# A change to a kernel

A Trainium2 kernel in raw Bass. Each change is traced through the code before it is run; then its result is given, and at the end why.

## The inputs

From the reference program:

~~~python
kernel_name = 'mk_gnn_resnorm_d2_gnn_r8_6a9ec3'
~~~

The reference program's inputs, by name, type and shape:

~~~text
x: float32 [6250, 128]
src: int32 [100000]
dst: int32 [100000]
edge_attr_2: float32 [100000, 2]
edge_attr_8: float32 [100000, 8]
L0_gnn_Wq: float32 [128, 128]
L0_gnn_bq: float32 [128]
L0_gnn_Wk: float32 [128, 128]
L0_gnn_bk: float32 [128]
L0_gnn_Wv: float32 [128, 128]
L0_gnn_bv: float32 [128]
L0_gnn_Wo: float32 [128, 128]
L0_gnn_bo: float32 [128]
L1_gnn_eW1: float32 [258, 128]
L1_gnn_eb1: float32 [128]
L1_gnn_eW2: float32 [128, 128]
L1_gnn_eb2: float32 [128]
L1_gnn_nW1: float32 [256, 128]
L1_gnn_nb1: float32 [128]
L1_gnn_nW2: float32 [128, 128]
L1_gnn_nb2: float32 [128]
~~~

## The kernel

This version passes the check below. Parts that the changes do not touch are left out, as marked.

~~~python
from contextlib import ExitStack
import concourse.bass as bass
from concourse import mybir
ALU = mybir.AluOpType
ACT = mybir.ActivationFunctionType
AX_X = mybir.AxisListType.X
F32 = mybir.dt.float32
BF16 = mybir.dt.bfloat16
I32 = mybir.dt.int32
P = 128
N = 6250
E = 100000
F = 128
H = 8
D = F // H
NW = -(-N // P)
NP = NW * P
LAST = N - (NW - 1) * P
ET = 784
LASTE = E - (P - 1) * ET
G = 4
NT = -(-(E // P + NW) // (2 * G)) * 2 * G
SLOTS = NT * P
PAIRS = NT // (2 * G)
R = 16
C_ATTR, C_DST, C_SL, C_ID = 8, 10, 11, 12
WC = NW + 1
NOSLOT = float(1 << 27)
CHUNKS = P // H
CT = NT // CHUNKS
LINE = CT * P
ACC = 4
AROWS = NP + P
ZC = 10
BIG = float(2 ** 100)
EPS = 1e-5
MARK = 1.1
# ... lines 38 to 43 stand in the diff
    return [stack.enter_context(nc.semaphore(n)) for n in names.split()]
class Epoch(ExitStack):
    def __init__(self):
        super().__init__()
        self.taken = []
    def enter_context(self, context):
        got = super().enter_context(context)
        self.taken.append(got)
        return got
def wait_count(eng, sem, count):
    if not isinstance(count, int) or count > 0:
        eng.wait_ge(sem, count)
def constants(c):
    nc, k = c.nc, c.stack
    sb = lambda n, s, d: k.enter_context(nc.sbuf_tensor(n, s, d))
    c.iota = sb("iota", [P, P], F32)
    c.iotab = sb("iota_by_tile", [P, P, PG], BF16)
    c.ident = sb("ident", [P, P], F32)
    c.identb = sb("identb", [P, P], BF16)
    c.tri = sb("tri", [P, P], BF16)
    c.ones = sb("ones", [P, P], BF16)
    c.win = {"src": sb("win_src", [1, NT], I32)}
    c.trash = sb("trash_row", [P, 1], F32)
    c.mark = sb("lane_mark", [P, 1], F32)
    c.unmark = sb("lane_unmark", [P, 1], F32)
    c.two = sb("two_marks", [P, G], F32)
    (s_set, s_lane) = semaphores(nc, c.sems, "const_set lane_number")
    with ExitStack() as t:
        ii = t.enter_context(nc.sbuf_tensor("iota_int", [P, P], I32))
        li = t.enter_context(nc.sbuf_tensor("lane_int", [P, 1], I32))
        lf = t.enter_context(nc.sbuf_tensor("lane_float", [P, 1], F32))
        with nc.Block() as block:
            @block.gpsimd
            def _(pool):
# ... lines 78 to 101 left out
def split_table(c, name):
    nc = c.nc
    s_part, s_rest = semaphores(nc, c.sems, f"{name}_part {name}_rest")
# ... lines 105 to 118 left out
def load_edges(c, a, e):
    nc = c.nc
    s_def, s_ids, s_win, s_lane = semaphores(nc, c.sems, "defaults_set ids_in window_of lane_of")
    c.s_rfill, c.s_azero = semaphores(nc, c.stack, "records_filled sums_zeroed")
    s_zero, s_rcopy = semaphores(nc, c.sems, "fill_zeroed record_parts")
    e.s_in, e.s_tail = semaphores(nc, c.stack, "edges_in tails_set")
# ... lines 125 to 172 left out
def each_pair(eng, step, lead=0, lag=0):
# ... lines 174 to 176 left out
    with eng.Fori(2, IT // 2 - 2) as i:
        for b in range(2):
            step(i, b)
    for i in range(IT // 2 - 2, IT // 2 + lag):
        for b in range(2):
            step(i, b)
def pair_at(i, b, by):
    n = b + by
    at = i + n // 2
    return at, n % 2, not isinstance(at, int) or 0 <= at < IT // 2
def count_nodes(c, e):
    nc = c.nc
    s_win, s_lane, s_mm, s_step, s_turn, s_past, s_row, s_cnt, s_pre = semaphores(
        nc, c.sems, "count_windows count_lanes counted base_step ends_turned tile_past tile_windows "
        "node_counts nodes_before")
    s_z, s_f, s_io, s_rec = semaphores(nc, c.sems, "zero_set float_masks tile_iota record_attrs")
    with ExitStack() as t:
# ... lines 194 to 214 left out
        with nc.Block() as block:
# ... lines 216 to 237 left out
            def _(dve):
# ... lines 239 to 249 left out
                dve.wait_ge(s_mm, IT + 1)
# ... lines 251 to 259 left out
                dve.wait_ge(s_turn, 1)
                dve.wait_ge(s_z, 3)
                step(dve.tensor_copy(endc[0:NW, :], ps_e[0:NW, 0:1]))
                dve.wait_ge(s_io, 2)
                dve.tensor_scalar(past[:, :], tio[:, :], endc[:, 0:1], None, ALU.is_ge).then_inc(s_past, 1)
                for j in range(2):
                    dve.wait_ge(s_row, j + 1)
                    dve.tensor_scalar(c.win["src"][0:1, j * HT:(j + 1) * HT], ps_w[j][0:1, 0:HT], float(NW - 1), None,
                                      ALU.min)
            @block.tensor
            def _(pe):
                pe.wait_ge(s_z, 1)
                pe.wait_ge(s_f, 2)
                pe.matmul(ps_c[:, 0:WC], c.ones[:, :], zero[:, 0:WC], start=True, stop=False)
                def count(i, b):
                    g = 2 * i + b
                    pe.wait_ge(s_win, g + 1)
                    pe.wait_ge(s_lane, g + 1)
                    for k in range(PG):
                        ins = pe.matmul(ps_c[:, 0:WC], ohl[:, b, :, k], ohw[:, b, :, k],
                                        start=False, stop=False, skip_group_check=True)
                    ins.then_inc(s_mm, 1)
                each_pair(pe, count)
                pe.matmul(ps_c[:, 0:WC], c.ones[:, :], zero[:, 0:WC], start=False, stop=True).then_inc(s_mm, 1)
                pe.wait_ge(s_cnt, 1)
                pe.matmul(ps_n[:, 0:NW], onef[:, :], hist[:, :], start=True, stop=True)
                pe.matmul(ps_n[:, 256:256 + NW], trif[:, :], hist[:, :], start=True, stop=True).then_inc(s_pre, 1)
                pe.wait_ge(s_step, 4)
                pe.transpose(ps_e[0:NW, 0:P], ends[:, :], c.ident[:, :]).then_inc(s_turn, 1)
                for j in range(2):
                    pe.wait_ge(s_past, 1)
                    pe.matmul(ps_w[j][:, 0:HT], c.ones[:, :], past[:, j * HT:(j + 1) * HT],
                              start=True, stop=True).then_inc(s_row, 1)
def place_and_project(c, e, a):
    nc = c.nc
    names = ("place_onehot_n place_onehot_w place_turned place_onehot_t place_gram place_earlier place_table_kept "
# ... lines 296 to 302 stand in the diff
    with ExitStack() as t:
        sb = lambda n, s, d: t.enter_context(nc.sbuf_tensor(n, s, d))
        ohl = sb("place_oh", [P, 2, P, PG], BF16)
        ohw = sb("place_ohw", [P, 2, WC, PG], BF16)
        lt = sb("place_oh_t", [P, PG, P], BF16)
        ltf = sb("place_oh_tf", [P, 2, PG, P], F32)
        gm = sb("place_earlier", [P, 2, PG, P], BF16)
        kept = sb("place_table", [P, 2, PG + 1, WC], F32)
        own = sb("place_masked", [P, PG, WC], F32)
        slot = sb("slot", [P, PG], F32)
        sloti = sb("sloti", [P, PG], I32)
        tile = sb("slot_tile_16", [P, PG], I32)
        mul = sb("slot_mul", [P, PG], I32)
        chunk = sb("slot_chunk_i", [P, PG], I32)
        lane = sb("slot_lane_f", [P, PG], F32)
        line = sb("slot_line_f", [P, PG], F32)
        idx = sb("row_idx", [P, 2, PG], I32)
        out = sb("rec_out", [P, 2, PG, R], F32)
        w = sb("w_qkv", [P, 3 * F], F32)
        bias = sb("b_qkv", [1, 3 * F], F32)
        one = sb("one_row", [1, P], F32)
        xt = sb("xt", [P, P], F32)
        kt = sb("k_rows", [P, F], F32)
        qv = sb("qv_rows", [P, 2 * F], F32)
        qp = sb("qv_parts", [P, 3, 2 * F], BF16)
        qr = sb("qv_rests", [P, 2, 2 * F], F32)
        pst = t.enter_context(nc.psum_tensor("ps_place_t", [P, PG * P], BF16))
        psg = t.enter_context(nc.psum_tensor("ps_gram", [P, PG * P], F32))
        pss = [t.enter_context(nc.psum_tensor(f"ps_slots{b}", [P, 512], F32)) for b in range(2)]
        pstab = t.enter_context(nc.psum_tensor("ps_table", [P, 512], F32))
        psx = t.enter_context(nc.psum_tensor("ps_qkv", [P, 512], F32))
        slots = [pss[b][:, 0:PG * WC].rearrange("p (k w) -> p k w", w=WC) for b in range(2)]
        with nc.Block() as block:
            @block.sync
            def _(sp):
# ... lines 338 to 343 left out
                def store(win):
                    sp.wait_ge(s_k, win + 1)
# ... lines 346 to 356 left out
            def _(dve):
# ... lines 358 to 387 left out
                def tables(win):
                    dve.wait_ge(s_qp, 3 * win + 3)
                    dve.sem_inc(s_ptab, 1)
                    dve.tensor_copy(c.tab[:, :, bass.ds(win * F, F)], qp[:, :, 0:F])
                    dve.tensor_copy(c.vtab[:, :, bass.ds(win * F, F)], qp[:, :, F:2 * F])
                def finish(i, b):
                    g = 2 * i + b
                    win = i if b == 1 else None
                    dve.wait_ge(s_slots, g + 1)
                    dve.tensor_tensor(own[:, :, :], slots[b], ohw[:, b].rearrange("p w k -> p k w"), ALU.mult).then_inc(s_msk, 1)
                    if win is not None:
                        part(win, 0)
                    dve.wait_ge(s_msk, g + 1)
                    dve.tensor_reduce(slot[:, :], own[:, :, :], AX_X, ALU.add).then_inc(s_red, 1)
                    if win is not None:
                        rest(win, 0)
                    dve.wait_ge(s_red, g + 1)
                    dve.tensor_copy(sloti[:, :], slot[:, :]).then_inc(s_int, 1)
                    dve.wait_ge(s_int, g + 1)
                    dve.tensor_scalar(tile[:, :], sloti[:, :], 7, 4, ALU.arith_shift_right,
                                      ALU.logical_shift_left).then_inc(s_tile, 1)
                    if win is not None:
                        part(win, 1)
                    dve.wait_ge(s_tile, g + 1)
                    dve.tensor_scalar(mul[:, :], tile[:, :], 1261.0, None, ALU.mult).then_inc(s_mul, 1)
                    dve.scalar_tensor_tensor(out=lane[:, :], in0=tile[:, :], scalar=-float(P // CHUNKS), in1=slot[:, :],
                                             op0=ALU.mult, op1=ALU.add).then_inc(s_lane, 1)
                    if win is not None:
                        rest(win, 1)
                    dve.wait_ge(s_mul, g + 1)
                    dve.tensor_scalar(chunk[:, :], mul[:, :], 20, None, ALU.arith_shift_right).then_inc(s_chunk, 1)
                    dve.wait_ge(s_lane, g + 1)
                    dve.scalar_tensor_tensor(out=line[:, :], in0=lane[:, :], scalar=float(NT), in1=tile[:, :],
                                             op0=ALU.mult, op1=ALU.add).then_inc(s_line, 1)
                    if win is not None:
# ... lines 423 to 429 stand in the diff
                    if win is not None:
                        tables(win)
                def step(i, b):
                    for by, work in ((1, earlier), (2, nodes), (0, finish), (2, windows)):
                        at, half, there = pair_at(i, b, by)
                        if there:
                            work(at, half)
                each_pair(dve, step, lead=1)
            @block.scalar
            def _(act):
                for acc in c.acc_dram:
                    rows = acc.rearrange("(p r) f -> p (r f)", p=P)
                    for j in range(AROWS // P // ZC):
                        act.dma_start(rows[:, j * ZC * F:(j + 1) * ZC * F], c.fill[:, :]).then_inc(c.s_azero, 16)
                def keep(i, b):
                    g = 2 * i + b
                    wait_count(act, s_slots, g - 1)
                    act.wait_ge(s_hist, g + 1)
                    act.activation(kept[:, b].rearrange("p k w -> p (k w)"), pstab[:, 0:(PG + 1) * WC],
                                   ACT.Copy).then_inc(s_tab, 1)
                def turned(i, b):
                    g = 2 * i + b
                    act.wait_ge(s_tr, g + 1)
                    wait_count(act, s_gram, g)
                    wait_count(act, s_slots, g - 1)
                    act.activation(lt[:, :, :].rearrange("p k n -> p (k n)"), pst[:, :], ACT.Copy).then_inc(s_lt, 1)
                    act.activation(ltf[:, b].rearrange("p k n -> p (k n)"), pst[:, :], ACT.Copy).then_inc(s_lt, 1)
                def window(win):
                    act.wait_ge(s_mm, win + 1)
                    wait_count(act, s_qp, 3 * win)
                    act.activation(qv[:, 0:F], psx[:, 0:F], ACT.Copy, scale=0.25)
                    act.activation(qv[:, F:2 * F], psx[:, 2 * F:3 * F], ACT.Copy).then_inc(s_qv, 1)
                    wait_count(act, s_kout, 16 * win)
                    act.activation(kt[:, :], psx[:, F:2 * F], ACT.Copy).then_inc(s_k, 1)
                def step(i, b):
# ... lines 465 to 467 left out
                    if b == 0 and (not isinstance(i, int) or 0 <= i < NW):
# ... lines 469 to 474 left out
            def _(pe):
                pe.wait_ge(s_w, 96)
                pe.wait_ge(s_one, 1)
                def project(win):
                    pe.wait_ge(s_x, 16 * win + 16)
                    wait_count(pe, s_qv, win)
                    wait_count(pe, s_k, win)
# ... lines 482 to 497 left out
                def count(i, b):
                    g = 2 * i + b
                    table = pstab[:, 0:(PG + 1) * WC].rearrange("p (k w) -> p k w", w=WC)
                    before = e.start[:, :] if isinstance(g, int) and g == 0 else kept[:, 1 - b, PG, :]
# ... lines 502 to 507 left out
                                        ohw[:, b, :, k].unsqueeze(1).to_broadcast([P, PG - k, WC]),
                                        start=False, stop=True, skip_group_check=True)
                    ins.then_inc(s_hist, 1)
                def slots_of(i, b):
                    g = 2 * i + b
                    pe.wait_ge(s_gm, g + 1)
                    pe.wait_ge(s_tab, g + 1)
                    pe.wait_ge(s_lt, 2 * g + 2)
                    wait_count(pe, s_msk, g - 1)
                    for k in range(PG):
                        pe.matmul(slots[b][:, k, :], ltf[:, b, k, :], kept[:, b, k, :], start=True, stop=False)
                        ins = pe.matmul(slots[b][:, k, :], gm[:, b, k, :], ohw[:, b, :, k], start=False, stop=True)
                    ins.then_inc(s_slots, 1)
                def step(i, b):
                    here = pair_at(i, b, 0)[2]
                    ahead, half, any_ahead = pair_at(i, b, 1)
                    later, later_half, any_later = pair_at(i, b, 2)
                    if here:
                        slots_of(i, b)
                    if any_ahead:
                        count(ahead, half)
                        gram(ahead, half)
                    if b == 0 and here:
                        project(i)
                    if any_later:
                        turn(later, later_half)
                each_pair(pe, step, lead=1)
            @block.gpsimd
            def _(pool):
                pool.memset(one[:, :], 1.0).then_inc(s_one, 1)
                pool.wait_ge(c.s_rfill, 16 * (NT // RF))
                def send(i, b):
                    g = 2 * i + b
                    pool.wait_ge(s_rec, g + 1)
# ... lines 542 to 553 stand in the diff
    for g in range(-lead, rings * RING):
        step(g, g % RING)
    with eng.Fori(rings, groups // RING - 1) as i:
        for r in range(RING):
            step(RING * i + r, r)
    for g in range(groups - RING, groups + lag):
        step(g, g % RING)
# ... lines 561 to 568 stand in the diff
def lane_onehot(dve, c, t0, n, out):
    return dve.tensor_tensor(out, c.iotab[:, :, 0:n], c.lane[:, bass.ds(t0, n)].unsqueeze(1).to_broadcast([P, P, n]),
                             ALU.is_equal)
def load_records(c):
    nc = c.nc
    (s_r,) = semaphores(nc, c.sems, "records_in")
    with nc.Block() as block:
        @block.vector
        def _(dve):
            dve.wait_ge(s_r, 16)
            dve.tensor_copy(c.lane[:, :], c.rec[:, :, C_SL])
        @block.sync
        def _(sp):
            sp.dma_start(c.rec[:, :, :].rearrange("p t r -> p (t r)"), c.rec_dram[:, :]).then_inc(s_r, 16)
            sp.wait_ge(s_r, 16)
def score(c):
    nc = c.nc
    names = ("sc_onehot sc_turned sc_onehot_t sc_q sc_index sc_prod sc_dot sc_score sc_line sc_kept sc_ids sc_ids_t "
             "sc_ids_kept sc_ids_shift sc_steps")
# ... lines 588 to 594 stand in the diff
    with ExitStack() as t:
        sb = lambda n, s, d: t.enter_context(nc.sbuf_tensor(n, s, d))
        oh = sb("sc_oh", [P, 2, P, SG], BF16)
        oht = sb("sc_oht", [P, 2, SG, P], BF16)
        idx = sb("sc_idx", [P, RING, SG], I32)
        kg = sb("sc_k", [P, RING, SG * F], F32)
        prod = sb("sc_prods", [P, SG * F], F32)
        dot = sb("sc_dots", [P, SG, H], F32)
        block_sc = sb("sc_block", [P, 2, P], F32)
        block_id = sb("sc_block_ids", [P, 2, P], F32)
        psq = [t.enter_context(nc.psum_tensor(f"ps_q{b}", [P, 1024], F32)) for b in range(2)]
        pst = t.enter_context(nc.psum_tensor("ps_oht", [P, 1024], BF16))
        psl = t.enter_context(nc.psum_tensor("ps_line", [P, 512], F32))
        psi = t.enter_context(nc.psum_tensor("ps_ids", [P, 512], F32))
        with nc.Block() as block:
            @block.gpsimd
            def _(pool):
                pool.memset(c.idt[:, 0:1], -5.0).then_inc(s_init, 1)
                def gather(g, r):
                    pool.wait_ge(s_idx, g + 1)
# ... lines 615 to 623 stand in the diff
                dve.wait_ge(s_init, 1)
                def index(g, r):
                    dve.tensor_copy(idx[:, r, :], c.rec[:, bass.ds(g * SG, SG), C_DST]).then_inc(s_idx, 1)
                def one_hots(g, r):
                    wait_count(dve, s_tr, g - 1)
                    lane_onehot(dve, c, g * SG, SG, oh[:, r % 2]).then_inc(s_oh, 1)
                def ids(g, r):
                    if r % 2 == 0:
                        wait_count(dve, s_idt, g - 2)
                        dve.tensor_copy(block_id[:, r // 2].rearrange("p (c h) -> p c h", h=H),
                                        c.rec[:, bass.ds(g * SG, CHUNKS), C_ID].unsqueeze(2).to_broadcast([P, CHUNKS, H])
                                        ).then_inc(s_ids, 2)
# ... lines 636 to 642 stand in the diff
                    dve.tensor_reduce(flat, prod[:, :].rearrange("p (j d) -> p j d", d=D), AX_X,
                                      ALU.add).then_inc(s_dot, 1)
                def add_mask(g, r):
                    dve.wait_ge(s_dot, g + 1)
                    if r % 2 == 0:
                        wait_count(dve, s_line, g - 2)
                    dve.tensor_tensor(block_sc[:, r // 2, r % 2 * GH:(r % 2 + 1) * GH].rearrange("p (k h) -> p k h", h=H),
                                      dot[:, :, :], c.rec[:, bass.ds(g * SG, SG), 0:H], ALU.add).then_inc(s_sc, 1)
                def breaks(g, r):
                    if r % 2 == 0:
                        return
                    dve.wait_ge(s_idk, g + 1)
                    if isinstance(g, int) and g == 1:
                        dve.tensor_copy(c.first_id[:, :], c.idt[:, 1:2])
                    dve.tensor_tensor(c.pen[:, bass.ds((g - 1) * GH, P)], c.idt[:, 1:P + 1], c.idt[:, 0:P],
                                      ALU.not_equal).then_inc(s_steps, 2)
                def step(g, r):
                    for by, work in ((0, product), (3, index), (3, one_hots), (0, dots), (0, ids), (-2, breaks),
                                     (0, add_mask)):
                        at, slot, there = group_at(g, r, by, NS)
                        if there:
                            work(at, slot)
                each_group(dve, step, lead=3, lag=2, rings=2, groups=NS)
            @block.scalar
            def _(act):
                def one_hots(g, r):
                    act.wait_ge(s_tr, g + 1)
                    wait_count(act, s_q, g - 1)
                    act.activation(oht[:, r % 2].rearrange("p k n -> p (k n)"), pst[:, :], ACT.Copy).then_inc(s_oht, 1)
                def lines(g, r):
                    if r % 2 == 0:
                        return
                    act.wait_ge(s_line, g + 1)
                    act.activation(c.sc[:, bass.ds((g - 1) * GH, P)], psl[:, 0:P], ACT.Copy).then_inc(s_kept, 2)
                    act.wait_ge(s_idt, g + 1)
                    wait_count(act, s_steps, g - 1)
                    if not (isinstance(g, int) and g == 1):
# ... lines 680 to 682 left out
                def step(g, r):
                    for by, work in ((2, one_hots), (-1, lines)):
                        at, slot, there = group_at(g, r, by, NS)
                        if there:
                            work(at, slot)
                each_group(act, step, lead=2, lag=1, rings=2, groups=NS)
            @block.tensor
            def _(pe):
                def turn(g, r):
                    pe.wait_ge(s_oh, g + 1)
                    wait_count(pe, s_oht, g)
                    for k in range(SG):
                        ins = pe.transpose(pst[:, k * P:(k + 1) * P], oh[:, r % 2, :, k], c.identb[:, :])
                    ins.then_inc(s_tr, 1)
                def queries(g, r):
# ... lines 698 to 701 left out
                    for k in range(SG):
# ... lines 703 to 715 left out
                def step(g, r):
                    for by, work in ((2, turn), (1, queries), (-1, lines)):
                        at, slot, there = group_at(g, r, by, NS)
                        if there:
                            work(at, slot)
                each_group(pe, step, lead=2, lag=1, rings=2, groups=NS)
def softmax(c):
    nc = c.nc
    names = ("sm_step sm_masks sm_cols sm_shifted sm_heads sm_spread sm_less sm_exp sm_sum")
    (s_step, s_mask, s_col, s_shift, s_head, s_spread, s_less, s_exp, s_sum) = semaphores(
        nc, c.sems, names)
    QUARTERS = 4
    QL = LINE // QUARTERS
    with ExitStack() as t:
# ... lines 730 to 749 left out
        with nc.Block() as block:
            @block.vector
            def _(dve):
# ... lines 753 to 771 left out
                dve.sem_inc(s_col, 1)
# ... lines 773 to 782 left out
                dve.sem_inc(s_col, 1)
# ... lines 784 to 787 left out
                def carried(n, at, neutral, along, back, op0, op1):
                    step(dve.tensor_scalar(cols[:, 0:CHUNKS], by_chunk[:, :], at, None, ALU.mult))
                    dve.sem_inc(s_col, 1)
# ... lines 791 to 798 left out
                    dve.sem_inc(s_spread, 1)
# ... lines 800 to 846 left out
def weigh(c):
# ... lines 848 to 850 left out
    (s_oh, s_tr, s_oht, s_v, s_dst, s_away, s_row, s_same, s_con, s_mrg, s_first, s_pick, s_idx, s_out) = semaphores(
        nc, c.sems, names)
    s_sent = semaphores(nc, c.stack, "we_sent0 we_sent1 we_sent2 we_sent3")
    s_turn, s_added, s_pad = semaphores(nc, c.sems, "we_scatter_turn we_sum_free we_padded")
    s_inv, s_weight, s_first_turned, s_kept = semaphores(
        nc, c.sems, "we_inverse we_weight we_first_turned we_weight_kept")
# ... lines 857 to 859 left out
    with ExitStack() as t:
# ... lines 861 to 865 left out
        dst = sb("we_dsts", [P, RING, G], F32)
        away = sb("we_aways", [P, RING, G], F32)
        first = sb("we_firsts", [P, 2, G], F32)
        pick = sb("we_picks", [P, 2, G], F32)
        idx = sb("we_idx", [P, RING, G], I32)
        con = sb("we_rows", [P, 2, G, F + 1], F32)
        rows = sb("we_merged_rows", [P, RING, G, F + 1], F32)
# ... lines 873 to 878 left out
        with nc.Block() as block:
            @block.gpsimd
            def _(pool):
                def scatter(g, r):
                    pool.wait_ge(s_out, g + 1)
                    pool.wait_ge(s_idx, g + 1)
                    pool.sem_inc(s_turn, 1)
                    for k in range(G):
                        wait_count(pool, s_sent[k], 16 * g)
                        pool.sem_inc(s_added, 1)
                        pool.indirect_dma_start(c.acc_dram[k][:, :], bass.IndirectOffsetOnAxis(ap=idx[:, r, k:k + 1], axis=0),
                                                rows[:, r, k, 0:F], None, compute_op=ALU.add).then_inc(s_sent[k], 16)
                each_group(pool, scatter)
                for k in range(G):
                    pool.wait_ge(s_sent[k], 16 * NG)
            @block.vector
            def _(dve):
                dve.tensor_copy(con[:, :, :, F], c.mark[:, 0:1].unsqueeze(2).to_broadcast([P, 2, G])).then_inc(s_pad, 1)
                def inverse(g, r):
                    if r == 0:
                        cols = bass.ds(g * GH, P)
                        dve.reciprocal(total[:, cols], total[:, cols]).then_inc(s_inv, RING)
                def divide(g, r):
                    if r == 0:
                        cols = bass.ds(g * GH, P)
                        dve.wait_ge(s_inv, g + RING)
                        wait_count(dve, s_kept, g)
                        dve.tensor_tensor(share[:, :], c.sc[:, cols], total[:, cols], ALU.mult).then_inc(s_weight, RING)
                def front(g, r):
# ... lines 908 to 910 left out
                    wait_count(dve, s_same, g - RING + 1)
                    dve.tensor_copy(dst[:, r, :], rec[:, :, C_DST]).then_inc(s_dst, 1)
                    wait_count(dve, s_pick, g - RING + 1)
# ... lines 914 to 921 left out
                def weighed(g, r):
                    b = r % 2
                    dve.wait_ge(s_v, g + 1)
                    dve.wait_ge(s_kept, g - r + RING)
# ... lines 926 to 939 left out
                def index(g, r):
                    b = r % 2
                    dve.wait_ge(s_pick, g + 1)
                    for k in range(G):
                        wait_count(dve, s_sent[k], 16 * (g - RING + 1))
                    dve.tensor_scalar(idx[:, r, :], pick[:, b, :], c.trash[:, 0:1], None, ALU.add).then_inc(s_idx, 1)
                def step(g, r):
                    for by, work in ((-2, test), (-1, alike), (-2, choose), (2, front), (-2, index), (-1, weighed),
                                     (3, divide), (4, inverse)):
                        at, slot, there = group_at(g, r, by)
                        if there:
                            work(at, slot)
# ... lines 952 to 955 left out
            def _(act):
                def weights(g):
                    act.activation(c.sc[:, bass.ds(g * GH, P)], psw, ACT.Copy).then_inc(s_kept, RING)
                def turned(g, r):
                    act.wait_ge(s_tr, g + 1)
                    if r == RING - 1 and group_at(g, r, 1)[2]:
# ... lines 962 to 965 left out
                def leave(g, r):
                    act.wait_ge(s_mrg, g + 1)
                    for k in range(G):
                        wait_count(act, s_sent[k], 16 * (g - RING + 1))
                    wait_count(act, s_first, g - RING + 1)
                    act.activation(rows[:, r], merged[r % 2][:, :, 0:F + 1], ACT.Copy).then_inc(s_out, 1)
                def step(g, r):
                    for by, work in ((0, turned), (-2, leave)):
                        at, slot, there = group_at(g, r, by)
                        if there:
                            work(at, slot)
# ... lines 977 to 980 left out
            def _(pe):
                pe.wait_ge(s_pad, 1)
                def turn_weights(g):
                    pe.wait_ge(s_weight, g + RING)
                    return pe.transpose(psw, share[:, :], c.ident[:, :])
                turn_weights(0).then_inc(s_first_turned, 1)
                pe.wait_ge(s_kept, RING)
                def turn(g, r):
# ... lines 989 to 991 left out
                    if r == RING - 1 and group_at(g, r, 1)[2]:
# ... lines 993 to 1022 left out
                def step(g, r):
                    for by, work in ((1, turn), (0, values), (-1, merge), (0, rows_of)):
                        at, slot, there = group_at(g, r, by)
                        if there:
                            work(at, slot)
                each_group(pe, step, lead=1, lag=1)
def collect(c):
    nc = c.nc
    s_add, s_tr, s_out = semaphores(nc, c.sems, "co_added co_turned co_sums")
    s_in = semaphores(nc, c.sems, "co_in0 co_in1")
# ... lines 1033 to 1086 left out
def batch_size(g):
    return NW % BW if isinstance(g, int) and g == BATCHES - 1 else BW
# ... lines 1089 to 1091 left out
def at_batches(g, b, works):
    for by, work in works:
        if not isinstance(g, int) or 0 <= g + by < BATCHES:
# ... lines 1095 to 1099 left out
def add_projected(c, a):
    nc = c.nc
    s_w, s_set, s_turn, s_acc, s_o, s_res = semaphores(nc, c.sems, "ap_in ap_set ap_turn ap_acc ap_o ap_res")
    s_x = semaphores(nc, c.sems, "ap_x_in0 ap_x_in1")
    with ExitStack() as t:
# ... lines 1105 to 1111 left out
        with nc.Block() as block:
# ... lines 1113 to 1129 left out
            def _(act):
                def sums_in(g, b):
                    n = batch_size(g) * P
                    wait_count(act, s_o, g - 1)
                    act.sem_inc(s_turn, 1)
# ... lines 1135 to 1162 left out
def normalise_table(c, name, rows, last):
    nc = c.nc
    (s_eps, s_sum, s_mean, s_cen, s_sq, s_var, s_std, s_rstd, s_norm, s_out) = semaphores(
        nc, c.sems, " ".join(f"{name}_{n}" for n in "eps sum mean centred square var std rstd normed out".split()))
# ... lines 1167 to 1235 left out
def edge_inputs(c, a):
    nc = c.nc
    s_w, s_set, s_turn, s_dturn, s_xs, s_tr, s_x1t, s_x1tab, s_ab, s_a, s_b = semaphores(
        nc, c.sems, "ei_in ei_set ei_turn ei_dve_turn ei_rows ei_turned ei_x1t ei_x1_table ei_ab ei_a ei_b")
    s_bo = semaphores(nc, c.sems, "ei_b_out0 ei_b_out1")
    with ExitStack() as t:
# ... lines 1242 to 1251 left out
        with nc.Block() as block:
# ... lines 1253 to 1256 left out
            def _(sp):
# ... lines 1258 to 1260 left out
                def store(g, b):
                    sp.wait_ge(s_b, g + 1)
# ... lines 1263 to 1267 left out
            def _(act):
                def rows_in(g, b, m):
                    wait_count(act, s_tr, g - 1)
                    act.sem_inc(s_turn, 1)
# ... lines 1272 to 1277 left out
                def destination_half(g, b, m):
                    act.wait_ge(s_ab, g + 1)
                    wait_count(act, s_bo[b], batch_count(g, b) - 16)
                    act.activation(bt[:, b, 0:m, :].rearrange("p w f -> p (w f)"), psb[b][:, 0:m * F],
                                   ACT.Copy).then_inc(s_b, 1)
# ... lines 1283 to 1285 left out
            def _(pe):
# ... lines 1287 to 1294 left out
                def halves(g, b, m):
                    pe.wait_ge(s_x1t, g + 1)
                    wait_count(pe, s_a, g - 1)
                    wait_count(pe, s_b, g - 1)
# ... lines 1299 to 1306 left out
            def _(dve):
                def table(g, b, m):
                    dve.wait_ge(s_x1t, g + 1)
                    dve.sem_inc(s_dturn, 1)
                    dve.tensor_copy(c.x1t[:, bass.ds(g * BW * P, m * P)], x1t[:, b, 0:m * P]).then_inc(s_x1tab, 1)
                def source_half(g, b, m):
                    dve.wait_ge(s_ab, g + 1)
                    dve.sem_inc(s_dturn, 1)
                    dve.tensor_copy(c.work[:, bass.ds(g * BW * F, m * F)], psa[b][:, 0:m * F]).then_inc(s_a, 1)
                each_batch(dve, lambda g, b: at_batches(g, b, ((0, table), (-1, source_half))), lag=1)
def attribute_parts(c, a, parts, weights):
    nc = c.nc
    s_w, s_part, s_rest, s_wp, s_sel, s_z = semaphores(nc, c.sems, "ap_w ap_part ap_rest ap_wp ap_sel ap_zeroed")
# ... lines 1320 to 1340 left out
                attrs = c.rec[:, :, C_ATTR:C_ATTR + 2]
                dve.tensor_copy(rest[:, :, :], attrs).then_inc(s_rest, 1)
                dve.wait_ge(s_rest, 1)
                for i in range(3):
                    dve.tensor_copy(view(i), flat).then_inc(s_part, 1)
                    dve.wait_ge(s_part, i + 1)
                    if i < 2:
                        dve.tensor_tensor(flat, flat, view(i), ALU.subtract).then_inc(s_rest, 1)
                        dve.wait_ge(s_rest, i + 2)
                dve.wait_ge(s_w, 16 * (K // 2))
                for i in range(3):
                    dve.tensor_copy(wp[:, i, :], wr[:, :]).then_inc(s_wp, 1)
                    dve.wait_ge(s_wp, 2 * i + 1)
                    dve.tensor_tensor(wr[:, :], wr[:, :], wp[:, i, :], ALU.subtract).then_inc(s_wp, 1)
                    dve.wait_ge(s_wp, 2 * i + 2)
                dve.tensor_reduce(pair[:, :], c.ident[:, 0:K].rearrange("p (n a) -> p n a", a=2), AX_X,
                                  ALU.add).then_inc(s_sel, 1)
                dve.wait_ge(s_sel, 1)
                dve.tensor_reduce(sel[:, :, :], pair[:, :].rearrange("p (j i k) -> p j k i", j=3, i=3), AX_X,
                                  ALU.add).then_inc(s_sel, 1)
                dve.wait_ge(s_sel, 2)
                n = 2
                for k in range(G):
                    dve.tensor_scalar(weights[:, k, :], wp[:, 0, :], sel[:, 0, k:k + 1], None, ALU.mult).then_inc(s_sel, 1)
                    n += 1
                    for i in (1, 2):
                        dve.wait_ge(s_sel, n)
                        dve.scalar_tensor_tensor(out=weights[:, k, :], in0=wp[:, i, :], scalar=sel[:, i, k:k + 1],
                                                 in1=weights[:, k, :], op0=ALU.mult, op1=ALU.add).then_inc(s_sel, 1)
                        n += 1
def edges(c, a):
    nc = c.nc
    names = ("ed_weights ed_padded ed_onehot ed_onehot_f ed_turned ed_onehot_t ed_index ed_attr ed_z ed_sum_z ed_h "
             "ed_h_turned ed_h_t ed_o ed_f ed_sums ed_added ed_bias")
# ... lines 1375 to 1381 stand in the diff
        sb = lambda n, s, d: t.enter_context(nc.sbuf_tensor(n, s, d))
        parts = c.work[:, 0:NT * 3].bitcast(BF16)
        wc = sb("w_attr", [P, G, F], BF16)
        attribute_parts(c, a, parts, wc)
        w2 = sb("w_2", [P, F], F32)
        b2 = sb("b_2", [P, F], F32)
        b2p = sb("b_2_parts", [P, 3, F], BF16)
        b2k = sb("b_2_rows", [P, F], BF16)
        oh = sb("ed_oh", [P, RING, P, G], BF16)
        ohf = sb("ed_ohf", [P, 2, P, G], F32)
        oht = sb("ed_oht", [P, 2, G + 1, P], BF16)
        idx = sb("ed_idx", [P, RING, G], I32)
        bg = sb("ed_bg", [P, RING, G * F], F32)
        attr = sb("ed_attrs", [P, RING, P], BF16)
        h = sb("ed_hs", [P, 2, G * F], F32)
        ht = sb("ed_hts", [P, 2, GP], F32)
        ef = sb("ed_efs", [P, 2, G, F], F32)
        pst = t.enter_context(nc.psum_tensor("ps_ed_oht", [P, 1024], BF16))
        psz = [t.enter_context(nc.psum_tensor(f"ps_z{b}", [P, 512], F32)) for b in range(2)]
        psh = t.enter_context(nc.psum_tensor("ps_ed_ht", [P, 512], F32))
        pso = [t.enter_context(nc.psum_tensor(f"ps_ed_o{b}", [P, 512], F32)) for b in range(2)]
        pss = [t.enter_context(nc.psum_tensor(f"ps_ed_s{b}", [P, 512], F32)) for b in range(2)]
        with nc.Block() as block:
            @block.sync
            def _(sp):
                sp.dma_start(w2[:, :], a["eW2"]).then_inc(s_w, 16)
                sp.dma_start(b2[:, :], row_vector(a["eb2"], F)).then_inc(s_w, 16)
            @block.gpsimd
            def _(pool):
                pool.memset(attr[:, :, :], 0.0).then_inc(s_pad, 1)
                def gather(g, r):
                    pool.wait_ge(s_idx, g + 1)
# ... lines 1414 to 1422 stand in the diff
                def index(g, r):
                    dve.tensor_copy(idx[:, r, :], c.rec[:, bass.ds(g * G, G), C_DST]).then_inc(s_idx, 1)
                def front(g, r):
                    wait_count(dve, s_tr, g - RING + 1)
                    wait_count(dve, s_ohf, g - RING + 1)
                    lane_onehot(dve, c, g * G, G, oh[:, r]).then_inc(s_oh, 1)
                    dve.tensor_copy(attr[:, r, 0:K].rearrange("p (j x) -> p j x", j=3),
                                    parts[:, bass.ds(g * 6 * G, 6 * G)].unsqueeze(1).to_broadcast([P, 3, 6 * G])
                                    ).then_inc(s_at, 1)
# ... lines 1432 to 1438 stand in the diff
                    dve.wait_ge(s_oh, g + 1)
                    wait_count(dve, s_sum, g - 1)
                    dve.tensor_copy(ohf[:, r % 2].rearrange("p n k -> p (n k)"),
                                    oh[:, r].rearrange("p n k -> p (n k)")).then_inc(s_ohf, 1)
                def back(g, r):
                    win = load_windows(dve, c, c.dve_regs, "src", g)
                    dve.wait_ge(s_sum, g + 1)
                    for k in range(G):
                        dve.wait_ge(s_add, G * g + k + 1)
                        acc = c.vals[:, bass.ds(win[k] * P, P)]
                        dve.tensor_tensor(acc, acc, pss[r % 2][:, k * P:(k + 1) * P], ALU.add).then_inc(s_add, 1)
                def step(g, r):
                    for by, work in ((-1, summed), (3, index), (-2, widen), (2, front), (-4, back)):
                        at, slot, there = group_at(g, r, by)
                        if there:
                            work(at, slot)
                dve.memset(c.vals[:, :], 0.0).then_inc(s_add, 1)
                dve.wait_ge(s_pad, 1)
                dve.wait_ge(s_w, 32)
                n = 0
                for j in range(3):
                    dve.tensor_copy(b2p[:, j, :], b2[:, :]).then_inc(s_bias, 1)
                    n += 1
                    dve.wait_ge(s_bias, n)
                    if j < 2:
                        dve.tensor_tensor(b2[:, :], b2[:, :], b2p[:, j, :], ALU.subtract).then_inc(s_bias, 1)
                        n += 1
                        dve.wait_ge(s_bias, n)
                dve.tensor_scalar(b2k[:, :], b2p[:, 0, :], c.ident[:, 0:1], None, ALU.mult).then_inc(s_bias, 1)
                for j in (1, 2):
                    n += 1
                    dve.wait_ge(s_bias, n)
                    dve.scalar_tensor_tensor(out=b2k[:, :], in0=b2p[:, j, :], scalar=c.ident[:, j:j + 1],
                                             in1=b2k[:, :], op0=ALU.mult, op1=ALU.add).then_inc(s_bias, 1)
                each_group(dve, step, lead=3, lag=4, rings=2)
            @block.scalar
            def _(act):
# ... lines 1476 to 1492 left out
                def step(g, r):
                    for by, work in ((-1, hidden), (1, turned), (-1, columns), (-2, feature)):
                        at, slot, there = group_at(g, r, by)
                        if there:
                            work(at, slot)
                each_group(act, step, lead=1, lag=2, rings=2)
            @block.tensor
            def _(pe):
# ... lines 1501 to 1546 left out
                def step(g, r):
                    for by, work in ((1, turn), (0, inputs), (-3, sums), (-1, turn_hidden), (-2, second)):
                        at, slot, there = group_at(g, r, by)
                        if there:
                            work(at, slot)
                each_group(pe, step, lead=1, lag=3, rings=2)
def node_mlp(c, a):
    nc = c.nc
    s_w, s_set, s_pre, s_hid, s_o, s_res = semaphores(nc, c.sems, "nm_in nm_set nm_pre nm_hid nm_o nm_res")
    s_x = semaphores(nc, c.sems, "nm_x1_in0 nm_x1_in1")
# ... lines 1557 to 1619 left out
def clear_semaphores(c, sems):
    nc = c.nc
    with nc.Block() as block:
        @block.gpsimd
        def _(pool):
            for s in sems:
                pool.sem_clear(s)
def program(nc, a, out):
    with ExitStack() as stack:
        c = Ctx()
        c.nc, c.stack = nc, stack
# ... lines 1631 to 1640 left out
        with Epoch() as c.sems:
            constants(c)
            c.tab = sb(stack, "tab", [P, 3, NP], BF16)
            c.lane = sb(stack, "lanes", [P, NT], BF16)
            c.rec = sb(stack, "records", [P, NT, R], F32)
# ... lines 1646 to 1673 left out
            clear_semaphores(c, c.sems.taken)
        c.work = sb(stack, "work", [P, NP], F32)
        c.vals = sb(stack, "vals", [P, NP], F32)
        with ExitStack() as c.sems:
            collect(c)
            c.x1t = sb(stack, "x1t", [P, NP], F32)
# ... lines 1680 to 1704 left out
~~~

## The check

Each version is built for the chip and then run in the instruction-level simulator with its race detector on. The run must end, and the outputs must be finite and agree with the reference within bounds. A version can fail by a data race, a semaphore race, a deadlock, NaN or inf, wrong values, a read of memory that it has not written, or a refusal by the build. The simulator fills memory that was never written with NaN and refuses most reads of bytes that still belong to an earlier tile.

## Change 1, to the kernel above

~~~diff
--- before.py
+++ after.py
@@ -38,6 +38,7 @@
 PG = 8
 IT = ET // PG
 RF = NT // 16
+LANES = 4
 class Ctx:
     pass
 def semaphores(nc, stack, names):
@@ -296,7 +297,8 @@
              "place_counted place_slots masked slot slot_int slot_tile slot_scaled slot_lane slot_chunk slot_line row_index rec_slot")
     (s_ohl, s_ohw, s_tr, s_lt, s_gram, s_gm, s_tab, s_hist, s_slots, s_msk, s_red, s_int, s_tile, s_mul, s_lane, s_chunk,
      s_line, s_idx, s_rec) = semaphores(nc, c.sems, names)
-    s_sent = semaphores(nc, c.stack, "records_sent0 records_sent1")
+    s_sent = semaphores(nc, c.stack, "records_sent0 records_sent1 records_sent2 records_sent3")
+    (s_free,) = semaphores(nc, c.sems, "scatter_free")
     (s_turn,) = semaphores(nc, c.sems, "scatter_turn")
     (s_x, s_kout, s_w, s_one, s_mm, s_qv, s_k, s_qp, s_qr, s_ptab) = semaphores(
         nc, c.sems, "x_in k_out w_in one_set qkv_ready qv_read k_read qv_part qv_rest qv_table")
@@ -423,7 +425,8 @@
                         part(win, 2)
                     dve.wait_ge(s_chunk, g + 1)
                     dve.wait_ge(s_line, g + 1)
-                    wait_count(dve, s_sent[b], 16 * PG * i)
+                    for n in range(LANES):
+                        wait_count(dve, s_sent[n], 16 * (PG // LANES) * (g - 1))
                     dve.scalar_tensor_tensor(out=idx[:, b, :], in0=chunk[:, :], scalar=-float(NT - 1), in1=line[:, :],
                                              op0=ALU.mult, op1=ALU.add).then_inc(s_idx, 1)
                     dve.tensor_copy(out[:, b, :, :], e.rec[:, bass.ds(g * PG, PG), :]).then_inc(s_rec, 1)
@@ -542,12 +545,15 @@
                     pool.wait_ge(s_idx, g + 1)
                     pool.sem_inc(s_turn, 1)
                     for j in range(PG):
+                        n = j % LANES
+                        wait_count(pool, s_sent[n], 16 * ((PG // LANES) * g + j // LANES))
+                        pool.sem_inc(s_free, 1)
                         pool.indirect_dma_start(
                             c.rec_rows, bass.IndirectOffsetOnAxis(ap=idx[:, b, j:j + 1], axis=0),
-                            out[:, b, j, :], None, bounds_check=SLOTS - 1, oob_is_err=False).then_inc(s_sent[b], 16)
+                            out[:, b, j, :], None, bounds_check=SLOTS - 1, oob_is_err=False).then_inc(s_sent[n], 16)
                 each_pair(pool, send)
-                for b in range(2):
-                    pool.wait_ge(s_sent[b], 16 * PG * (IT // 2))
+                for n in range(LANES):
+                    pool.wait_ge(s_sent[n], 16 * (PG // LANES) * IT)
 NG = NT // G
 RING = 4
 def each_group(eng, step, lead=0, lag=0, groups=NG, rings=1):
@@ -561,8 +567,6 @@
 def group_at(g, r, by, groups=NG):
     there = not isinstance(g, int) or 0 <= g + by < groups
     return g + by, (r + by) % RING, there
-def ring_count(g, r, each):
-    return (g - r + RING) * (each // RING)
 def load_windows(eng, c, regs, side, g, n=1):
     eng.reg_load(regs[:n * G], c.win[side][0:1, bass.ds(g * G, n * G)])
     return [eng.snap(r, min_val=0, max_val=NW - 1) for r in regs[:n * G]]
@@ -588,7 +592,7 @@
     (s_oh, s_tr, s_oht, s_q, s_idx, s_prod, s_dot, s_sc, s_line, s_kept, s_ids, s_idt, s_idk, s_shift,
      s_steps) = semaphores(nc, c.sems, names)
     s_k = semaphores(nc, c.stack, "sc_k_in0 sc_k_in1 sc_k_in2 sc_k_in3")
-    s_turn, s_init = semaphores(nc, c.sems, "sc_gather_turn sc_init")
+    s_turn, s_init, s_began = semaphores(nc, c.sems, "sc_gather_turn sc_init sc_gather_begun")
     SG = 2 * G
     GH = SG * H
     NS = NT // SG
@@ -615,9 +619,12 @@
                     wait_count(pool, s_prod, g - RING + 1)
                     pool.sem_inc(s_turn, 1)
                     for k in range(SG):
+                        n = k % LANES
+                        wait_count(pool, s_k[n], 16 * (SG // LANES * g + k // LANES))
+                        pool.sem_inc(s_began, 1)
                         pool.indirect_dma_start(kg[:, r, k * F:(k + 1) * F], None, c.k_dram[:, :],
                                                 bass.IndirectOffsetOnAxis(ap=idx[:, r, k:k + 1], axis=0)
-                                                ).then_inc(s_k[r], 16)
+                                                ).then_inc(s_k[n], 16)
                 each_group(pool, gather, groups=NS)
             @block.vector
             def _(dve):
@@ -636,7 +643,8 @@
                 flat = dot[:, :, :].rearrange("p k h -> p (k h)")
                 def product(g, r):
                     dve.wait_ge(s_q, g + 1)
-                    dve.wait_ge(s_k[r], ring_count(g, r, 16 * SG))
+                    for n in range(LANES):
+                        dve.wait_ge(s_k[n], 16 * (SG // LANES) * (g + 1))
                     dve.tensor_tensor(prod[:, :], psq[r % 2][:, :], kg[:, r, :], ALU.mult).then_inc(s_prod, 1)
                 def dots(g, r):
                     dve.wait_ge(s_prod, g + 1)
@@ -1375,7 +1383,7 @@
     (s_w, s_pad, s_oh, s_ohf, s_tr, s_oht, s_idx, s_at, s_z, s_zs, s_h, s_htr, s_ht, s_o, s_f, s_sum,
      s_add, s_bias) = semaphores(nc, c.sems, names)
     s_b = semaphores(nc, c.stack, "ed_b_in0 ed_b_in1 ed_b_in2 ed_b_in3")
-    (s_turn,) = semaphores(nc, c.sems, "ed_gather_turn")
+    s_turn, s_began = semaphores(nc, c.sems, "ed_gather_turn ed_gather_begun")
     K = 9 * 2 * G
     GP = G * P
     with ExitStack() as t:
@@ -1414,9 +1422,11 @@
                     wait_count(pool, s_zs, g - RING + 1)
                     pool.sem_inc(s_turn, 1)
                     for k in range(G):
+                        wait_count(pool, s_b[k], 16 * g)
+                        pool.sem_inc(s_began, 1)
                         pool.indirect_dma_start(bg[:, r, k * F:(k + 1) * F], None, c.b_dram[:, :],
                                                 bass.IndirectOffsetOnAxis(ap=idx[:, r, k:k + 1], axis=0)
-                                                ).then_inc(s_b[r], 16)
+                                                ).then_inc(s_b[k], 16)
                 each_group(pool, gather)
             @block.vector
             def _(dve):
@@ -1432,7 +1442,8 @@
                 def summed(g, r):
                     b = r % 2
                     dve.wait_ge(s_z, g + 1)
-                    dve.wait_ge(s_b[r], ring_count(g, r, 16 * G))
+                    for n in range(LANES):
+                        dve.wait_ge(s_b[n], 16 * (g + 1))
                     wait_count(dve, s_htr, g - 1)
                     dve.tensor_tensor(h[:, b, :], psz[b][:, :], bg[:, r, :], ALU.add).then_inc(s_zs, 1)
                 def widen(g, r):
~~~

### Trace

1. The diff, in order.
- Constant `LANES = 4`.
- `place_and_project`: `s_sent` grows from 2 to 4 semaphores on `c.stack`; new `s_free` in `c.sems`.
- DVE `finish`: one wait on `s_sent[b]` becomes four waits, guarding `idx[:, b]` and `out[:, b]`.
- Pool `send`: lane `n = j % 4`, a wait and a `sem_inc(s_free)` before each scatter into `c.rec_rows`; the final drain is recounted.
- `ring_count` is deleted.
- `score`: new `s_began`; gathers into `kg` increment `s_k[k % 4]` after a wait; `product` waits on four lanes.
- `edges`: new `s_began`; gathers into `bg` increment `s_b[k]` after a wait; `summed` waits on four lanes.

2. Sizes. ET = 784 and PG = 8 give IT = 98. NW = 49, E // P = 781, sum 830, and `-(-830 // 8)` form gives 104, so NT = 832. NG = 208, SG = 8, NS = 104. `PG // LANES` = 2, `SG // LANES` = 2, and G = 4 equals LANES. All divisions are exact, so no lane gets an uneven share.

3. Scatter counts. Does the Pool wait name exactly the DMAs already issued on its lane? At g = 0, j = 0..3 the count is 0 and `wait_count` emits nothing. At j = 4..7 it is 16·(0 + 1) = 16, one earlier DMA on the lane. At g = 1 it is 32 then 48. At g = 50: 1600, then 1616, after 100 and 101 DMAs. At g = 97: 3104, then 3120. The last DMA brings the lane to 3136, and the drain waits for 16·2·98 = 3136. Each lane therefore has one DMA in flight. The Trainium skill on DMA says that two DMAs in flight on one semaphore can fill an intermediate count before the first has landed; here the next DMA on a lane is issued only after the full prior count, so an intermediate multiple of 16 has a single meaning.

4. Guard on `idx[:, b]` and `out[:, b]`. Group g overwrites the half last used by group g-2. Groups 0..g-2 number g-1, each with two DMAs per lane, so the required value is 32·(g-1), as written. g = 0 gives -32 and g = 1 gives 0: both skipped, and neither half has had a reader. g = 2 gives 32: group 0's j = n and j = n+4 both landed. g = 97 gives 3072. Four lanes cover j = 0..7. Both writes follow the waits on the DVE:
`dve.scalar_tensor_tensor(out=idx[:, b, :], ...)` and `dve.tensor_copy(out[:, b, :, :], ...)`. The old wait, 128·i on `s_sent[b]`, covered the same groups. The halves are protected.

5. Could this circle wait? `finish` at g needs groups up to g-2 landed. `send(g-2)` needs `s_idx` and `s_rec` at g-1, both produced by `finish(g-2)` earlier on the DVE, and its own earlier lane DMAs, which need nothing further. The dependence always points backwards; no cycle.

6. New Pool neighbours. `pool.sem_inc(s_free, 1)` sits between the wait and the DMA. Nothing waits on `s_free`; it reaches 784. The `s_idx` wait, and the `s_rec` wait printed at the top of `send`, remain ahead of the loop. The same sequence, wait, `sem_inc(s_added)`, indirect DMA, stands in `weigh`, so the operand forms are legal. The drain ends the block with all scatters landed, so `load_records` reads completed rows.

7. Score gathers. For g = 0: none, then 16. g = 1: 32, 48. g = 50: 1600, 1616. g = 103: 3296, 3312, ending at 3328. `product` waits for 32·(g+1): g = 0 gives 32, g = 103 gives 3328, reachable with no later DMA. Can an early gather of g+1 complete a lane's count for g? That gather is behind the Pool wait for 32·(g+1), so no. All eight column blocks of `kg[:, r]` belong to the four lanes waited on.

8. Reuse in score. `kg[:, r]` is refilled after `wait_count(pool, s_prod, g - RING + 1)`: at g = 4 it requires 1, product(0) finished. `idx` slot: the DVE step at g runs `product` at g, then `index` at g+3, whose slot is (g-1) % 4. product(g-1) ran in the previous step and waited for all lanes of g-1, so gathers reading that slot have landed. At g = 1, index(4) writes slot 0, after product(0)'s wait for 32. The first steps, -3 to 0, fill slots 0 to 3 without reuse.

9. Edges gathers. Lane k takes one DMA per group; the Pool wait is 16·g: 0, 16, ..., 3312 at g = 207, ending at 3328. `summed` waits for 16·(g+1) on each of lanes 0..3, which are all four k. `bg` reuse rests on `s_zs` at g-3. For `idx`, step g runs `summed` at g-1 first and `index` at g+3 next, the same slot (g-1) % 4; the wait value 16·g on every lane covers group g-1. At g = 1: `summed(0)` waits for 16, then `index(4)` rewrites slot 0. At the last trips, g = 208, `summed(207)` waits for 3328, which all lanes reach. Pool at g needs summed(g-4), whose gathers were issued four groups earlier, so no deadlock.

10. Removal of `ring_count`. Its two printed callers, `product` and `summed`, are both rewritten. Printed waits on `weigh`'s `s_sent[k]` use plain counts, and batch code uses `batch_count`. Unprinted lines cannot be checked; no printed line still calls it.

11. Semaphore lifetime and number. `s_free` and the score `s_began` are in the Epoch cleared by `clear_semaphores`, which runs in a later block and after the Pool's own increments. `s_sent` gains two on `c.stack`, whose four-wide names are distinct. Printed allocations in the first epoch come to about 125 together with the stack's, against the 256 on the core, of which some are reserved, and five extra should fit. The lane maximum 3328 equals what `weigh` already waits for, `16 * NG`. No SBUF or PSUM is added.

12. Dynamic indices. In `Fori` trips, g is an expression such as `RING * i + r`; `2 * g + 1` times 16 is affine, like `16 * (g - RING + 1)` in `weigh`. The Trainium skill does not say how many such values fit in registers; the new ones are two per unrolled half or slot.

13. Weighing. No count is off at the first, middle or last trip, every buffer reuse keeps its guard, and the lanes tighten the meaning of each wait. The riskiest new access is the rewrite of `idx[:, b]` and `out[:, b]` under in-flight scatters, closed by `wait_count(dve, s_sent[n], 16 * (PG // LANES) * (g - 1))` over four lanes. The version is expected to pass, with residual doubt over unprinted lines and register use.

Verdict before the run: it passes the check (chance of passing: 90 in 100).

### Result

The version passed the check. It also gave the right result on a Trainium2 chip.

## Why change 1 passed

A near version failed with a semaphore race:

~~~text
SemaphoreRace: Pool (I-2149) waits for semaphore $176 sc_k_in0 >= 16, which can be met by Pool (I-2138) (incremented it to 16) and also by Pool (I-2147) (incremented it to 64): on hardware the wait may pass after either.
~~~

From that version to this one:

~~~diff
--- before.py
+++ after.py
@@ -568,14 +568,4 @@
     there = not isinstance(g, int) or 0 <= g + by < groups
     return g + by, (r + by) % RING, there
-def ring_count(g, r, each):
-    return (g - r + RING) * (each // RING)
-def few_under_way(pool, arrived, began, g, r, k, size):
-    if k >= LANES:
-        at, slot, n = g, r, k - LANES + 1
-    else:
-        at, slot, n = g - 1, (r - 1) % RING, size - LANES + k + 1
-    if not (isinstance(at, int) and at < 0):
-        pool.wait_ge(arrived[slot], (at - slot) * (16 * size // RING) + 16 * n)
-        pool.sem_inc(began, 1)
 def load_windows(eng, c, regs, side, g, n=1):
     eng.reg_load(regs[:n * G], c.win[side][0:1, bass.ds(g * G, n * G)])
@@ -630,8 +620,10 @@
                     pool.sem_inc(s_turn, 1)
                     for k in range(SG):
-                        few_under_way(pool, s_k, s_began, g, r, k, SG)
+                        n = k % LANES
+                        wait_count(pool, s_k[n], 16 * (SG // LANES * g + k // LANES))
+                        pool.sem_inc(s_began, 1)
                         pool.indirect_dma_start(kg[:, r, k * F:(k + 1) * F], None, c.k_dram[:, :],
                                                 bass.IndirectOffsetOnAxis(ap=idx[:, r, k:k + 1], axis=0)
-                                                ).then_inc(s_k[r], 16)
+                                                ).then_inc(s_k[n], 16)
                 each_group(pool, gather, groups=NS)
             @block.vector
@@ -652,5 +644,6 @@
                 def product(g, r):
                     dve.wait_ge(s_q, g + 1)
-                    dve.wait_ge(s_k[r], ring_count(g, r, 16 * SG))
+                    for n in range(LANES):
+                        dve.wait_ge(s_k[n], 16 * (SG // LANES) * (g + 1))
                     dve.tensor_tensor(prod[:, :], psq[r % 2][:, :], kg[:, r, :], ALU.mult).then_inc(s_prod, 1)
                 def dots(g, r):
@@ -1430,8 +1423,9 @@
                     pool.sem_inc(s_turn, 1)
                     for k in range(G):
-                        few_under_way(pool, s_b, s_began, g, r, k, G)
+                        wait_count(pool, s_b[k], 16 * g)
+                        pool.sem_inc(s_began, 1)
                         pool.indirect_dma_start(bg[:, r, k * F:(k + 1) * F], None, c.b_dram[:, :],
                                                 bass.IndirectOffsetOnAxis(ap=idx[:, r, k:k + 1], axis=0)
-                                                ).then_inc(s_b[r], 16)
+                                                ).then_inc(s_b[k], 16)
                 each_group(pool, gather)
             @block.vector
@@ -1449,5 +1443,6 @@
                     b = r % 2
                     dve.wait_ge(s_z, g + 1)
-                    dve.wait_ge(s_b[r], ring_count(g, r, 16 * G))
+                    for n in range(LANES):
+                        dve.wait_ge(s_b[n], 16 * (g + 1))
                     wait_count(dve, s_htr, g - 1)
                     dve.tensor_tensor(h[:, b, :], psz[b][:, :], bg[:, r, :], ALU.add).then_inc(s_zs, 1)
~~~

The easiest place to break is the added throttle on the Pool gathers. It waits in the middle of a group, while other gathers are under way.

In the near version all eight gathers of a score group used `.then_inc(s_k[r], 16)`. At g = 0, k = 4, `few_under_way` waited for `s_k[0]` >= 16, with gathers k = 0 to 3 issued. The message shows this: the wait can be met by I-2138 (to 16) or I-2147 (to 64), likely the first and fourth gathers. The rule at stake is that an increment which the wait did not count must be ordered after the wait or after the increments that it counted; the message reports one ordered after neither. The Trainium skill on DMA gives the hardware ground: engines finish independently, so DMAs sharing a semaphore can fill an intermediate count.

Here `n = k % LANES` picks the semaphore. `wait_count(pool, s_k[n], 16 * (SG // LANES * g + k // LANES))` demands every earlier increment of that lane before the next gather. At k = 4 only gather 0 has raised `s_k[0]`, so 16 has one meaning. `product` waits for 32·(g+1) on all four lanes, so it covers eight gathers.

In `edges`, the old helper at g = 1, k = 0 waited for 16 on `s_b[0]` after four gathers had been issued on it, the same pattern (not run separately). `wait_count(pool, s_b[k], 16 * g)` and four waits in `summed` remove it.

The trace in hindsight. The forecast was right. Steps 3 and 7 decided it: one DMA in flight per lane, with 16 and 32 recounted correctly.

Step 4 is loose in "covered the same groups": the old `16 * PG * i` on `s_sent[b]` counted only groups of parity b; the new waits count every group 0 to g-2. Both protect the half.

Step 12 is false in "two per unrolled half or slot": in `edges` the Pool has one new value, `16 * g`, and `summed` one.

Step 11's "about 125" is somewhat high, since the printed allocations come to 117 with the new ones; that count and the placing of `score` in the Epoch rest on left-out calls. Step 10 also leaned on unprinted lines for further callers of `ring_count`. The pass settles that the semaphores fit, no call to the deleted name is reached, and the build accepts the wait values.

To carry over. When a change limits DMAs in flight by waiting on intermediate counts, check at every such wait that each DMA on the semaphore which the wait does not count is ordered after the wait or after the DMAs that it counts, and that the consumer waits on all the lanes that filled its buffer.
